# A change to a kernel

A Trainium2 kernel in raw Bass. Each change is traced through the code before it is run; then its result is given, and at the end why.

## The inputs

From the reference program:

~~~python
kernel_name = 'mk_seq_postln_d1_jaxref_r8_f21b35'
~~~

The reference program's inputs, by name, type and shape:

~~~text
L0_attn_x: float32 [8, 512, 128]
L0_attn_Wq: float32 [128, 128]
L0_attn_bq: float32 [128]
L0_attn_Wk: float32 [128, 128]
L0_attn_bk: float32 [128]
L0_attn_Wv: float32 [128, 128]
L0_attn_bv: float32 [128]
L0_attn_Wo: float32 [128, 128]
L0_attn_bo: float32 [128]
L0_ffn_wf: float32 [128, 128]
L0_ffn_uf: float32 [128, 128]
L0_ffn_bf: float32 [128]
L0_ffn_wi: float32 [128, 128]
L0_ffn_ui: float32 [128, 128]
L0_ffn_bi: float32 [128]
L0_ffn_wc: float32 [128, 128]
L0_ffn_uc: float32 [128, 128]
L0_ffn_bc: float32 [128]
L0_ffn_wo: float32 [128, 128]
L0_ffn_uo: float32 [128, 128]
L0_ffn_bo: float32 [128]
L0_ffn_in_c: float32 [128]
~~~

## The kernel

This version passes the check below. Parts that the changes do not touch are left out, as marked.

~~~python
from contextlib import ExitStack
import concourse.bass as bass
from concourse import mybir
ALU = mybir.AluOpType
ACT = mybir.ActivationFunctionType
F32 = mybir.dt.float32
F32R = mybir.dt.float32r
T = 8
N = 512
D = 128
C = N // D
DZ = D + 1
H = C // 2
STEPS = [(0, 0, C), (1, 0, C), (2, 0, C), (3, 0, C), (4, 0, H), (5, 0, H), (4, H, C), (6, 0, H),
         (7, 0, H), (5, H, C), (6, H, C), (7, H, C)]
FULL_PERIODS = 6
UNITS = [(0, 2, 0), (2, 2, 0), (4, 2, 0), (6, 2, 0), (0, 2, H), (2, 2, H), (4, 2, H), (6, 1, H), (7, 1, H)]
DVE_NORM = [1, 1, 2, 2, 2, 3, 0, 2, 2]
IN_PSUM = (6, 7, 8)
SHARED_LN = (0, 6)
BIAS_BY_PE = 4
FIRST_SPLIT = 5
VAR_BY_POOL = (0, 1, 2)
DIRECT = (0, 4)
PRELOADED = (5, 6, 7, 8)
LN_EPS = 1e-5
Z_EPS = 1e-6
WK_T, WQ_T = range(2)
WV, WO_T = range(2)
GATES = 3
BQ, BF, BI, BC, C0, BV = range(6)
COLS = 6
BK_ROW, BOUT_ROW = range(2)
HIGH, LOW, ONE = 0, 32, 64
WARM_UP = 8
def build(nc, x, xt, w_kq, w_vo_in, w_gate, w_out, rows, att_row, out):
    with ExitStack() as ctx:
        def sb(name, shape, dt=F32):
            return ctx.enter_context(nc.sbuf_tensor(name, shape, dt))
        def bank(name):
            return ctx.enter_context(nc.psum_tensor(name, [D, N], F32))
        def sem(name):
            return ctx.enter_context(nc.semaphore(name))
        x_rows = sb("x_rows", [D, T, C, D])
        x_cols = sb("x_cols", [D, T, C, D])
        wkq = sb("wkq", [D, 2 * D + COLS])
        wvo_in = sb("wvo_in", [D, 2, D])
        wgate = sb("wgate", [D, 2 * GATES, D])
        wout = sb("wout", [D, 2, D])
        col = wkq[:, 2 * D:]
        row = sb("row", [LOW + 1, 2, D])
        batt = sb("batt", [D, D])
        bk_wide = sb("bk_wide", [D, D])
        ident = sb("ident", [D, D])
        ones_r = sb("ones_r", [D, D], F32R)
        minus_half = sb("minus_half", [D, C])
        minus_one = sb("minus_one", [D, 1])
        half_b = sb("half_b", [D, 2])
        s0 = sb("s0", [D, 1])
        first_b = sb("first_b", [D, GATES])
        wgate_hi = sb("wgate_hi", [D, 2 * GATES, D], F32R)
        wgate_lo = sb("wgate_lo", [D, 2 * GATES, D], F32R)
        uo_half = sb("uo_half", [D, D])
        bv_wide = sb("bv_wide", [D, D])
        w_vo = sb("w_vo", [D, D])
        bias_z = sb("bias_z", [D, DZ])
        eps_z = sb("eps_z", [D, DZ])
        row_hi = sb("row_hi", [LOW + 1, 2, D], F32R)
        row_parts = sb("row_parts", [D, 2, D], F32R)
        table = sb("table", [D, 1])
        ident_r = sb("ident_r", [D, D], F32R)
        g_hi = sb("g_hi", [D, H * D], F32R)
        g_lo = sb("g_lo", [D, H * D], F32R)
        k_exp = sb("k_exp", [D, 2, C, D])
        k_rows = sb("k_rows", [D, 2, C, D])
        wq_hi = sb("wq_hi", [D, D], F32R)
        wq_lo = sb("wq_lo", [D, D], F32R)
        x_hi = sb("x_hi", [D, N], F32R)
        x_lo = sb("x_lo", [D, N], F32R)
        q_exp = sb("q_exp", [D, 2, N])
# ... lines 81 to 105 left out
        ps_f, ps_i, ps_c = bank("ps_f"), bank("ps_i"), bank("ps_c")
        ps_x1 = bank("ps_x1")
        ps_ctx = ctx.enter_context(nc.psum_tensor("ps_ctx", [D, 2, N], F32))
# ... lines 109 to 129 left out
        y_small_ok = sem("y_small_ok")
        st_ok, var_ok, rstd_ok, x1_ok = sem("st_ok"), sem("var_ok"), sem("rstd_ok"), sem("x1_ok")
        var2_ok, shift_ok = sem("var2_ok"), sem("shift_ok")
        minus_mean1_ok, shift1_ok, x1_act_ok = sem("minus_mean1_ok"), sem("shift1_ok"), sem("x1_act_ok")
        x1t_mm, x1c_ok, x1hi_ok, x1lo_ok = sem("x1t_mm"), sem("x1c_ok"), sem("x1hi_ok"), sem("x1lo_ok")
        f_mm, i_mm, c_mm = sem("f_mm"), sem("i_mm"), sem("c_mm")
        f_ok, i_ok, c_ok = sem("f_ok"), sem("i_ok"), sem("c_ok")
        keep_ok, new_ok, s_ok = sem("keep_ok"), sem("new_ok"), sem("s_ok")
        shi_ok = [sem(f"shi_ok{k}") for k in range(len(STEPS))]
        slo_ok = [sem(f"slo_ok{k}") for k in range(len(STEPS))]
        psum_w_mm = sem("psum_w_mm")
        out_mm, h_ok, w_ok, y2_ok, stored = sem("out_mm"), sem("h_ok"), sem("w_ok"), sem("y2_ok"), sem("stored")
        y2_act_ok = sem("y2_act_ok")
        g_pre_ok = sem("g_pre_ok")
        ident_r_ok, g_mm, g_hi_ok, g_lo_ok = sem("ident_r_ok"), sem("g_mm"), sem("g_hi_ok"), sem("g_lo_ok")
        block = ctx.enter_context(nc.Block())
        def small(a):
            return ps_k[:, 0:DZ] if a == T - 1 else ps_ctx[:, 1, 2 * DZ:3 * DZ]
        def ctx_of(b, half):
            if b < T - 1:
                return ctx_view[:, half]
            tile = ps_q[:, 0:2 * DZ] if half else ps_k[:, DZ:3 * DZ]
            return tile.rearrange("p (c d) -> p c d", d=DZ)
        def second_half(k):
            return STEPS[k][1] == H
        def before_in_bank(k):
            return max((j for j in range(k) if second_half(j) == second_half(k)), default=None)
        def dve_chunks(b):
            return range(H) if b in SHARED_LN else range(C)
        def x1_done(b, c):
            return sum(len(dve_chunks(j)) for j in range(b)) + c + 1
        def x1_low_done(t, c1):
            return t + 2 if t == T - 1 and c1 == C else t + 1
        def mean_of(n, c):
            return stats[:, n, c, 1:2]
        def rows_of(dram, t):
            return dram[t].rearrange("(p c) d -> p c d", c=C)
        def columns(k):
            _, c0, c1 = STEPS[k]
            return slice(c0 * D, c1 * D)
        def step_before(k):
            t, c0, _ = STEPS[k]
            return max(j for j in range(k) if STEPS[j][0] == t - 1 and STEPS[j][1] <= c0 < STEPS[j][2])
        def state(t):
            return s[:, t % 2].rearrange("p c d -> p (c d)")
        def blocks(u):
            t0, nt, c0 = UNITS[u]
            return [(t, c) for t in range(t0, t0 + nt) for c in (c0, c0 + 1)]
        def part_of(tile, u, t_first=0):
            t0, nt, c0 = UNITS[u]
            return tile[:, t_first + t0:t_first + t0 + nt, c0:c0 + H]
        def periods():
            for n in range(FULL_PERIODS):
                yield n + 1, n, n - 1 if n >= 1 else None, n - 2 if n >= 2 else None
        def sum_of(u):
            nt = UNITS[u][1]
            if u in IN_PSUM:
                return unit_bank[u][:, 0:nt * H * D].rearrange("p (t c d) -> p t c d", c=H, d=D)
            return part_of(x1, u)
        def act_norms(units):
            return sum(len(blocks(u)) - DVE_NORM[u] for u in range(units))
        @block.sync
        def _(sp):
            sp.dma_start(x_cols[:, 0], xt[0]).then_inc(x_cols_in[0], 16)
            sp.dma_start(row[:], rows.partition_broadcast(LOW + 1)).then_inc(row_in, 16)
            sp.dma_start(x_rows[:, 0], rows_of(x, 0)).then_inc(x_rows_in[0], 16)
            for t in range(1, T):
                sp.dma_start(x_cols[:, t], xt[t]).then_inc(x_cols_in[t], 16)
                sp.dma_start(x_rows[:, t], rows_of(x, t)).then_inc(x_rows_in[t], 16)
                if t == 1:
                    sp.dma_start(wgate[:], w_gate).then_inc(gate_in, 16)
                    sp.dma_start(bk_wide[:], rows[BK_ROW].partition_broadcast(D)).then_inc(bk_in, 16)
                if t == 3:
                    sp.dma_start(wout[:], w_out).then_inc(out_in, 16)
            for u, (t0, nt, c0) in enumerate(UNITS):
                sp.wait_ge(y2_ok, sum(DVE_NORM[:u + 1]))
                sp.wait_ge(y2_act_ok, act_norms(u + 1))
                sp.dma_start(out[t0:t0 + nt].rearrange("t (p c) d -> p t c d", c=C)[:, :, c0:c0 + H],
                             part_of(x1, u)).then_inc(stored, 16)
            sp.wait_ge(stored, 16 * len(UNITS))
        @block.gpsimd
        def _(pool):
            nc.gpsimd.memset(minus_one[:], -1.0).then_inc(minus_one_ok, 1)
            nc.gpsimd.memset(ident[:], 0.0).then_inc(pool_c, 1)
            nc.gpsimd.memset(minus_half[:], -0.5).then_inc(pool_c, 1)
            pool.wait_ge(pool_c, 2)
            nc.gpsimd.affine_select(out=ident[:], in_=ident[:], compare_op=ALU.not_equal, fill=1.0, base=0,
                                    pattern=[[-1, D]], channel_multiplier=1).then_inc(ident_ok, 1)
            def key_sums(a):
                pool.wait_ge(k_ok, a + 1)
                if a >= 1:
                    pool.wait_ge(k_sum_ok, a)
                nc.gpsimd.tensor_tensor(k_pair[:], k_rows[:, a % 2, 0:C // 2], k_rows[:, a % 2, C // 2:C],
                                        ALU.add).then_inc(k_pair_ok, 1)
                pool.wait_ge(k_pair_ok, a + 1)
                if a >= 2:
                    pool.wait_ge(kvo_mm, a - 1)
                nc.gpsimd.tensor_tensor(k_sum[:, a % 2], k_pair[:, 0], k_pair[:, 1], ALU.add).then_inc(k_sum_ok, 1)
            def reciprocal_root(b):
                pool.wait_ge(var_ok, b + 1)
                nc.gpsimd.tensor_tensor(rstd[:, b], var_eps[:, b], minus_half[:], ALU.pow).then_inc(rstd_ok, 1)
            def first_shift(b):
                pool.wait_ge(minus_mean1_ok, SHARED_LN.index(b) + 1)
                pool.wait_ge(rstd_ok, b + 1)
                nc.gpsimd.tensor_tensor(shift[:, b, H:C], minus_mean[:, b, H:C], rstd[:, b, H:C],
                                        ALU.mult).then_inc(shift1_ok, 1)
            def key_bias():
                pool.wait_ge(bk_in, 16)
                nc.gpsimd.tensor_scalar(bk_wide[:], bk_wide[:], 1.0, None, ALU.add).then_inc(bk_ok, 1)
            def second_variance(u):
                t0, nt, c0 = UNITS[u]
                pool.wait_ge(st_ok, T + u + 1)
                nc.gpsimd.tensor_scalar(part_of(var_eps, u, T), stats[:, T + t0:T + t0 + nt, c0:c0 + H, 2], 1.0 / D,
                                        LN_EPS, ALU.mult, ALU.add).then_inc(var2_ok, 1)
            def second_root(u):
                if u in VAR_BY_POOL:
                    pool.wait_ge(var2_ok, u + 1)
                else:
                    pool.wait_ge(var_ok, T + u - len(VAR_BY_POOL) + 1)
                nt = UNITS[u][1]
                nc.gpsimd.tensor_tensor(part_of(rstd, u, T), part_of(var_eps, u, T),
                                        minus_half[:, 0:nt * H].rearrange("p (t c) -> p t c", c=H),
                                        ALU.pow).then_inc(rstd_ok, 1)
            def state_low(k):
                pool.wait_ge(shi_ok[k], 1)
                t, part = STEPS[k][0], columns(k)
                nc.gpsimd.tensor_tensor(s_lo[:, t % 2, part], state(t)[:, part], s_hi[:, t % 2, part].bitcast(F32),
                                        ALU.subtract).then_inc(slo_ok[k], 1)
            def halve_weights():
                pool.wait_ge(gate_in, 16)
                nc.gpsimd.tensor_scalar(wgate[:, GATES:], wgate[:, GATES:], 0.5, None, ALU.mult).then_inc(halved_ok, 1)
            def halve_out_weight():
                pool.wait_ge(out_in, 16)
                nc.gpsimd.tensor_scalar(uo_half[:], wout[:, 1], 0.5, None, ALU.mult).then_inc(uo_ok, 1)
            key_sums(0)
            for k, a, b, t in periods():
                if t is not None and t >= 1:
                    pool.wait_ge(s_ok, t)
                    key_sums(a)
                    state_low(t - 1)
                if b is not None:
                    reciprocal_root(b)
                    if b in SHARED_LN:
# ... lines 273 to 288 left out
            halve_out_weight()
            for u in range(len(UNITS)):
                if u in VAR_BY_POOL:
                    second_variance(u)
                second_root(u)
        @block.tensor
        def _(pe):
            def warm_up():
                pe.wait_ge(ones_ok, 1)
                for _ in range(WARM_UP):
                    nc.tensor.matmul(ps_f[:], ones_r[:], ones_r[:].unsqueeze(1).to_broadcast([D, C, D]),
                                     start=True, stop=True)
            def keys(a):
# ... lines 302 to 313 left out
                if a >= BIAS_BY_PE:
                    mm.then_inc(k_mm, 1)
                    return
                if a == 0:
                    pe.wait_ge(rows_ok, 1)
                nc.tensor.matmul(ps_k[:], ones_r[:], row_parts[:, BK_ROW].unsqueeze(1).to_broadcast([D, C, D]),
                                 start=False, stop=True, skip_group_check=True).then_inc(k_mm, 1)
            def queries(a):
                if a >= 1:
                    pe.wait_ge(q_relu_ok, a)
                if a >= FIRST_SPLIT:
# ... lines 325 to 330 left out
                    nc.tensor.matmul(ps_q[:], wq_hi[:], x_lo[:], start=False, stop=True,
                                     skip_group_check=True).then_inc(q_mm, 1)
                    return
                nc.tensor.matmul(ps_q[:], wkq[:, WQ_T * D:(WQ_T + 1) * D], x_cols[:, a].rearrange("p c d -> p (c d)"),
                                 start=True, stop=True).then_inc(q_mm, 1)
            def keys_x(a):
                pe.wait_ge(x_rows_in[a], 16)
                pe.wait_ge(k_ok, a + 1)
                if 1 <= a < T - 1:
                    pe.wait_ge(y_small_ok, a)
                for c in range(C):
                    mm = nc.tensor.matmul(small(a)[:, 0:D], x_rows[:, a, c], k_rows[:, a % 2, c],
                                          start=(c == 0), stop=(c == C - 1))
                mm.then_inc(xk_mm, 1)
            def key_values(a):
                if a == 0:
                    pe.wait_ge(bias_z_ok, 1)
                    pe.wait_ge(w_vo_ok, 1)
                pe.wait_ge(k_sum_ok, a + 1)
                pe.wait_ge(xk_ok, a + 1)
                nc.tensor.matmul(small(a), k_sum[:, a % 2], bias_z[:], start=True, stop=False, skip_group_check=True)
                nc.tensor.matmul(small(a)[:, 0:D], xk[:, a % 2], w_vo[:], start=False, stop=True,
                                 skip_group_check=True).then_inc(kvo_mm, 1)
            def context(b):
                pe.wait_ge(q_ok, b + 1)
                pe.wait_ge(kvo_ok, b + 1)
                if 1 <= b < T - 1:
                    pe.wait_ge(y_ok, b)
                for c in range(C):
                    mm = nc.tensor.matmul(ctx_of(b, c // 2)[:, c % 2], q_cols[:, b % 2, c], kvo[:, b % 2],
                                          start=True, stop=True, skip_group_check=True)
                mm.then_inc(ctx_mm, 1)
            def x1_turned(b):
                if b == 0:
                    pe.wait_ge(ident_ok, 1)
                if b >= 1:
                    pe.wait_ge(x1c_ok, b)
                for c in range(C):
                    if c in dve_chunks(b):
                        pe.wait_ge(x1_ok, x1_done(b, c))
                    else:
                        pe.wait_ge(x1_act_ok, SHARED_LN.index(b) * H + c - H + 1)
                    mm = nc.tensor.transpose(ps_x1[:, c * D:(c + 1) * D], x1[:, b, c], ident[:])
                mm.then_inc(x1t_mm, 1)
            gates = [(f_ok, f_mm), (i_ok, i_mm), (c_ok, c_mm)]
            def gate_x_high(g, k):
                ps, used = gate_bank[second_half(k)][g], gates[g][0]
                t, part = STEPS[k][0], columns(k)
                if k == 0:
                    pe.wait_ge(split_lo, 1)
                elif before_in_bank(k) is not None:
                    pe.wait_ge(used, before_in_bank(k) + 1)
                elif g == 0:
                    pe.wait_ge(y_ok, T - 1)
                elif g == 1:
                    pe.wait_ge(y_small_ok, T - 1)
                else:
                    pe.wait_ge(y_ok, T)
                pe.wait_ge(x1hi_ok, t + 1)
# ... lines 390 to 393 left out
            def gate_x_low(g, k):
                ps, done = gate_bank[second_half(k)][g], gates[g][1]
                t, part = STEPS[k][0], columns(k)
                pe.wait_ge(x1lo_ok, x1_low_done(t, STEPS[k][2]))
                mm = nc.tensor.matmul(ps[:, part], wgate_hi[:, g], x1_lo[:, t, part], start=False, stop=(t == 0),
                                      skip_group_check=True)
                if t == 0:
                    mm.then_inc(done, 1)
            def gates_x(k):
                for g in range(GATES):
                    gate_x_high(g, k)
                for g in range(GATES):
                    gate_x_low(g, k)
# ... lines 407 to 419 left out
            def gates_x_high(k):
                for g in range(GATES):
                    gate_x_high(g, k)
            def gates_x_low(k):
                for g in range(GATES):
                    gate_x_low(g, k)
            def gates_s(k):
                for g in range(GATES):
                    gate_s(g, k)
            def out_x(u):
                ps = unit_bank[u]
                first_done = STEPS.index((T - 1, 0, H)) + 1
                if u == 0:
                    pe.wait_ge(out_in, 16)
                    pe.wait_ge(y_small_ok, T)
                if u == 1:
                    pe.wait_ge(f_ok, first_done)
                if u == 2:
                    pe.wait_ge(c_ok, first_done)
                if u == 4:
                    pe.wait_ge(w_ok, 1)
                pe.wait_ge(x1c_ok, T if u >= 3 else UNITS[u][0] + UNITS[u][1])
                if u in PRELOADED:
                    pe.wait_ge(g_pre_ok, PRELOADED.index(u) + 1)
                for j, (t, c) in enumerate(blocks(u)):
                    mm = nc.tensor.matmul(ps[:, j * D:(j + 1) * D], x1_cols[:, t, c], wout[:, 0],
                                          start=(j == 0 and u not in PRELOADED), stop=(u in PRELOADED),
                                          skip_group_check=True)
                if u in PRELOADED:
                    mm.then_inc(out_mm, 1)
                    return
                if u == 0 or u not in DIRECT:
                    return
                out_bias(u)
            def out_bias(u):
                ps, n = unit_bank[u], len(blocks(u))
                nc.tensor.matmul(ps[:, 0:n * D], ones_r[:], row_parts[:, BOUT_ROW].unsqueeze(1).to_broadcast([D, n, D]),
                                 start=False, stop=False, skip_group_check=True)
            def out_s(u):
                ps = unit_bank[u]
                if u == 0:
                    pe.wait_ge(uo_ok, 1)
                pe.wait_ge(s_ok, len(STEPS) if UNITS[u][2] else STEPS.index((T - 1, 0, H)) + 1)
                n = len(blocks(u))
                for j, (_, c) in enumerate(blocks(u)):
                    mm = nc.tensor.matmul(ps[:, j * D:(j + 1) * D], s[:, (T - 1) % 2, c], uo_half[:],
                                          start=False, stop=(j == n - 1), skip_group_check=True)
                mm.then_inc(out_mm, 1)
            def out_g(h):
                ps = g_bank[h]
                if h == 0:
                    pe.wait_ge(i_ok, STEPS.index((T - 1, 0, H)) + 1)
                else:
                    pe.wait_ge(g_lo_ok, 1)
                pe.wait_ge(uo_ok, 1)
                pe.wait_ge(s_ok, len(STEPS) if h else STEPS.index((T - 1, 0, H)) + 1)
                for j in range(H):
                    nc.tensor.matmul(ps[:, j * D:(j + 1) * D], s[:, (T - 1) % 2, h * H + j], uo_half[:],
# ... lines 478 to 480 left out
            def add_g(u):
                ps, nt = unit_bank[u], UNITS[u][1]
                if u == 1:
                    pe.wait_ge(ident_r_ok, 1)
                pe.wait_ge(g_hi_ok, 1)
                nc.tensor.matmul(ps[:, 0:nt * H * D], ident_r[:], g_hi[:].unsqueeze(1).to_broadcast([D, nt, H * D]),
                                 start=False, stop=False, skip_group_check=True)
                pe.wait_ge(g_lo_ok, 1)
                nc.tensor.matmul(ps[:, 0:nt * H * D], ident_r[:], g_lo[:].unsqueeze(1).to_broadcast([D, nt, H * D]),
                                 start=False, stop=True, skip_group_check=True).then_inc(out_mm, 1)
            def add_x1(u):
                t0, nt, c0 = UNITS[u]
                ps = unit_bank[u]
                pe.wait_ge(h_ok, u + 1)
                for j in range(nt):
                    mm = nc.tensor.matmul(ps[:, j * H * D:(j + 1) * H * D], ident[:],
                                          x1[:, t0 + j, c0:c0 + H].rearrange("p c d -> p (c d)"),
                                          start=False, stop=True, skip_group_check=True)
                mm.then_inc(psum_w_mm, 1)
            def setup_attention():
                pe.wait_ge(vo_in, 16)
                nc.tensor.matmul(ps_i[:, 0:D], wvo_in[:, WV], wvo_in[:, WO_T], start=True, stop=True,
                                 skip_group_check=True).then_inc(setup_mm, 1)
                pe.wait_ge(vecs_ok, 1)
                nc.tensor.matmul(ps_x1[:, 0:D], bv_wide[:], wvo_in[:, WO_T], start=True, stop=True,
                                 skip_group_check=True).then_inc(setup_mm, 1)
            def setup_gates():
                pe.wait_ge(halved_ok, 1)
                pe.wait_ge(s0_ok, 1)
                for g in range(GATES):
                    mm = nc.tensor.matmul(ps_c[:, g:g + 1], wgate[:, GATES + g], s0[:],
                                          start=True, stop=True, skip_group_check=True)
                mm.then_inc(setup_mm, 1)
# ... lines 514 to 517 left out
            for k, a, b, t in periods():
# ... lines 519 to 531 left out
                if t == 0:
# ... lines 533 to 539 left out
                    gate_x_low(2, t)
                    context(a)
                    continue
                if t is not None:
                    gates_x(t)
                    keys_x(a)
                    gate_s(0, t)
                key_values(a)
                if a == 1:
                    setup_gates()
                if t is not None:
                    gate_s(1, t)
                    gate_s(2, t)
                context(a)
                if b >= 2:
                    x1_turned(b)
            keys(7)
            queries(7)
            gates_x(4)
            keys_x(6)
            gate_s(0, 4)
            key_values(6)
            keys_x(7)
            gate_s(1, 4)
            gate_s(2, 4)
            context(6)
            key_values(7)
            x1_turned(5)
            context(7)
            gates_x(5)
            gates_s(5)
            gates_x(6)
            gates_s(6)
            x1_turned(6)
            out_x(0)
            gates_x(7)
            gates_s(7)
            x1_turned(7)
            gates_x(9)
            gates_x_high(8)
            out_bias(0)
            gates_x_low(8)
            gates_s(8)
            gates_s(9)
            out_x(1)
            out_s(0)
            out_g(0)
            gates_x(10)
            gates_s(10)
            add_g(1)
            out_x(2)
            add_g(2)
            gates_x(11)
            gates_s(11)
            out_x(3)
            add_g(3)
            out_x(4)
            out_g(1)
            out_s(4)
            out_x(5)
            out_x(6)
            out_x(7)
            out_x(8)
            add_x1(6)
            add_x1(7)
            add_x1(8)
        @block.scalar
        def _(act):
            act.dma_start(wkq[:], w_kq).then_inc(kq_in, 16)
            act.dma_start(wvo_in[:], w_vo_in).then_inc(vo_in, 16)
            act.dma_start(batt[:], att_row.partition_broadcast(D)).then_inc(batt_in, 16)
            act.wait_ge(minus_one_ok, 1)
            nc.scalar.activation(table[:], minus_one[:], ACT.Exp)
            def key_exp(a):
                act.wait_ge(k_mm, a + 1)
                nc.scalar.activation(k_exp[:, a % 2].rearrange("p c d -> p (c d)"), ps_k[:], ACT.Exp,
                                     bias=minus_one[:, 0:1]).then_inc(k_exp_ok, 1)
            def query_exp(a):
                act.wait_ge(q_mm, a + 1)
                nc.scalar.activation(q_exp[:, a % 2], ps_q[:], ACT.Exp, bias=col[:, BQ:BQ + 1]).then_inc(q_exp_ok, 1)
                nc.scalar.activation(q_relu[:, a % 2], ps_q[:], ACT.Relu, bias=col[:, BQ:BQ + 1]).then_inc(q_relu_ok, 1)
            def tanh(g, done, k, made, out_tile, scale, bias, ok):
                ps, part = gate_bank[second_half(k)][g], columns(k)
                act.wait_ge(done, k + 1)
                if k >= 1:
                    act.wait_ge(made, step_before(k) + 1)
                nc.scalar.activation(out_tile[:, part], ps[:, part], ACT.Tanh, bias=bias, scale=scale).then_inc(ok, 1)
            def forget_tanh(k):
                tanh(0, f_mm, k, keep_ok, th_f, 0.5, half_b[:, 0:1] if k else first_b[:, 0:1], f_ok)
            def input_tanh(k):
                tanh(1, i_mm, k, new_ok, th_i, 0.5, half_b[:, 1:2] if k else first_b[:, 1:2], i_ok)
                tanh(2, c_mm, k, new_ok, th_c, 1.0, col[:, BC:BC + 1] if k else first_b[:, 2:3], c_ok)
            def gates_tanh(k):
                forget_tanh(k)
                input_tanh(k)
            def state_high(k):
                act.wait_ge(s_ok, k + 1)
                t, part = STEPS[k][0], columns(k)
                nc.scalar.activation(s_hi[:, t % 2, part], state(t)[:, part], ACT.Copy).then_inc(shi_ok[k], 1)
            def g_high():
                act.wait_ge(g_mm, 1)
                nc.scalar.activation(g_hi[:], g_bank[0], ACT.Copy).then_inc(g_hi_ok, 1)
            def preload(u):
                nt = UNITS[u][1]
                act.wait_ge(g_mm, 2)
                if u == 5:
                    act.wait_ge(w_ok, 2)
                if u == 6:
                    act.wait_ge(w_ok, 3)
                nc.scalar.activation(unit_bank[u][:, 0:nt * H * D].rearrange("p (t m) -> p t m", t=nt),
                                     g_bank[1].unsqueeze(1).to_broadcast([D, nt, H * D]),
                                     ACT.Copy).then_inc(g_pre_ok, 1)
            def out_tanh(u):
                ps, n = unit_bank[u], len(blocks(u)) * D
                act.wait_ge(out_mm, u + 1)
                nc.scalar.activation(ps[:, 0:n], ps[:, 0:n], ACT.Tanh).then_inc(h_ok, 1)
            def normalise(u):
                act.wait_ge(shift_ok, u + 1)
                for t, c in blocks(u)[DVE_NORM[u]:]:
                    nc.scalar.activation(x1[:, t, c], sum_of(u)[:, t - UNITS[u][0], c - UNITS[u][2]], ACT.Identity,
                                         bias=shift[:, t, c:c + 1], scale=rstd[:, T + t, c:c + 1]).then_inc(y2_act_ok, 1)
            def first_normalise(b):
                act.wait_ge(shift1_ok, SHARED_LN.index(b) + 1)
                for c in range(H, C):
                    nc.scalar.activation(x1[:, b, c], x1[:, b, c], ACT.Identity, bias=shift[:, b, c:c + 1],
                                         scale=rstd[:, b, c:c + 1]).then_inc(x1_act_ok, 1)
            def key_bias(a):
                if a == BIAS_BY_PE:
                    act.wait_ge(bk_ok, 1)
                act.wait_ge(k_ok, a)
                nc.scalar.activation(ps_k[:].rearrange("p (c d) -> p c d", d=D),
                                     bk_wide[:].unsqueeze(1).to_broadcast([D, C, D]), ACT.Copy).then_inc(k_bias_ok, 1)
            def x_high(a):
                act.wait_ge(x_cols_in[a], 16)
                if a > FIRST_SPLIT:
                    act.wait_ge(q_mm, a)
                    act.wait_ge(x_lo_ok, a - FIRST_SPLIT)
                nc.scalar.activation(x_hi[:], x_cols[:, a].rearrange("p c d -> p (c d)"),
                                     ACT.Copy).then_inc(x_hi_ok, 1)
            def xk_copy(a):
                act.wait_ge(xk_mm, a + 1)
                nc.scalar.activation(xk[:, a % 2], small(a)[:, 0:D], ACT.Copy).then_inc(xk_ok, 1)
            def x1_high(b):
                act.wait_ge(x1t_mm, b + 1)
                nc.scalar.activation(x1_hi[:, b], ps_x1[:], ACT.Copy).then_inc(x1hi_ok, 1)
            def x1_whole(b):
                act.wait_ge(x1lo_ok, x1_low_done(b, C))
                nc.scalar.activation(x1_cols[:, b].rearrange("p c d -> p (c d)"), ps_x1[:],
                                     ACT.Copy).then_inc(x1c_ok, 1)
            act.wait_ge(kq_in, 16)
            key_exp(0)
            query_exp(0)
            act.wait_ge(setup_mm, 1)
            nc.scalar.activation(w_vo[:], ps_i[:, 0:D], ACT.Copy).then_inc(w_vo_ok, 1)
            act.wait_ge(ident_ok, 1)
            nc.scalar.activation(ident_r[:], ident[:], ACT.Copy).then_inc(ident_r_ok, 1)
            nc.scalar.activation(wq_hi[:], wkq[:, WQ_T * D:(WQ_T + 1) * D], ACT.Copy).then_inc(wq_hi_ok, 1)
            for k, a, b, t in periods():
                if a == 0:
                    xk_copy(a)
                key_exp(k)
                if a == 1:
                    xk_copy(a)
                    act.wait_ge(halved_ok, 1)
                    nc.scalar.activation(wgate_hi[:, GATES:2 * GATES], wgate[:, GATES:2 * GATES],
                                         ACT.Copy).then_inc(split_hi, 1)
                if t is not None and t >= 1:
                    state_high(t - 1)
                if t is not None:
                    x1_whole(t)
                if a == 2:
                    xk_copy(a)
                query_exp(k)
                if b == 0:
                    first_normalise(b)
                if a == 0:
                    act.wait_ge(gate_in, 16)
                    nc.scalar.activation(wgate_hi[:, 0:GATES], wgate[:, 0:GATES], ACT.Copy).then_inc(split_hi, 1)
                if k + 1 >= FIRST_SPLIT:
                    x_high(k + 1)
                if a > 2:
                    xk_copy(a)
                if t is not None:
                    forget_tanh(t)
                    key_bias(k + 1)
                    input_tanh(t)
                if b is not None:
                    x1_high(b)
            key_exp(7)
            state_high(3)
            x1_whole(4)
            query_exp(7)
            xk_copy(6)
            forget_tanh(4)
            xk_copy(7)
            input_tanh(4)
            x1_high(5)
            state_high(4)
            x1_whole(5)
            gates_tanh(5)
            first_normalise(6)
            x1_high(6)
            state_high(5)
            gates_tanh(6)
            x1_whole(6)
            gates_tanh(7)
            x1_high(7)
            state_high(7)
            state_high(6)
            gates_tanh(8)
            x1_whole(7)
            gates_tanh(9)
            out_tanh(0)
            state_high(9)
            g_high()
            gates_tanh(10)
            out_tanh(1)
            state_high(10)
            out_tanh(2)
            normalise(0)
            gates_tanh(11)
            out_tanh(3)
            normalise(1)
            preload(5)
            out_tanh(4)
            preload(6)
            out_tanh(5)
            preload(7)
            preload(8)
            out_tanh(6)
            normalise(2)
            out_tanh(7)
            out_tanh(8)
            normalise(3)
            normalise(4)
            normalise(5)
            normalise(6)
        @block.vector
        def _(dve):
            def setup():
                nc.vector.memset(ones_r[:].bitcast(F32), 1.0).then_inc(ones_ok, 1)
                nc.vector.memset(row_parts[:].bitcast(F32), 0.0).then_inc(dve_c, 1)
                nc.vector.memset(bias_z[:], 1.0).then_inc(dve_c, 1)
                nc.vector.memset(eps_z[:], Z_EPS).then_inc(dve_c, 1)
                dve.wait_ge(dve_c, 3)
                nc.vector.memset(row_parts[ONE:ONE + 1, BK_ROW].bitcast(F32), 1.0).then_inc(dve_c, 1)
                dve.wait_ge(dve_c, 4)
                dve.wait_ge(row_in, 16)
                nc.vector.tensor_copy(row_hi[LOW:LOW + 1], row[LOW:LOW + 1]).then_inc(dve_c, 1)
                nc.vector.tensor_copy(row_parts[HIGH:HIGH + 1], row[HIGH:HIGH + 1]).then_inc(dve_c, 1)
                dve.wait_ge(dve_c, 6)
                nc.vector.tensor_tensor(row_parts[LOW:LOW + 1], row[LOW:LOW + 1], row_hi[LOW:LOW + 1].bitcast(F32),
                                        ALU.subtract).then_inc(rows_ok, 1)
                dve.wait_ge(kq_in, 16)
                dve.wait_ge(ones_ok, 1)
                nc.vector.tensor_scalar(bv_wide[:], ones_r[:].bitcast(F32), col[:, BV:BV + 1], None,
                                        ALU.mult).then_inc(vecs_ok, 1)
                nc.vector.tensor_scalar(half_b[:], col[:, BF:BI + 1], 0.5, None, ALU.mult).then_inc(dve_c, 1)
                nc.vector.tensor_scalar(s0[:], col[:, C0:C0 + 1], 2.0, None, ALU.mult).then_inc(s0_ok, 1)
            def setup_products():
                dve.wait_ge(batt_in, 16)
                nc.vector.tensor_scalar(eps_z[:, 0:D], batt[:], Z_EPS, None, ALU.mult).then_inc(eps_z_ok, 1)
                dve.wait_ge(setup_mm, 2)
                nc.vector.tensor_tensor(bias_z[:, 0:D], ps_x1[:, 0:D], batt[:], ALU.add).then_inc(bias_z_ok, 1)
            def first_biases():
                dve.wait_ge(setup_mm, 3)
                nc.vector.tensor_tensor(first_b[:], ps_c[:, 0:GATES], col[:, BF:BC + 1], ALU.add).then_inc(first_b_ok, 1)
                dve.wait_ge(first_b_ok, 1)
                nc.vector.tensor_scalar(first_b[:, 0:2], first_b[:, 0:2], 0.5, None, ALU.mult).then_inc(first_b_ok, 1)
            def split_low():
                dve.wait_ge(split_hi, 1)
                nc.vector.tensor_tensor(wgate_lo[:, 0:GATES], wgate[:, 0:GATES], wgate_hi[:, 0:GATES].bitcast(F32),
                                        ALU.subtract).then_inc(split_lo, 1)
            def split_state_low():
                dve.wait_ge(split_hi, 2)
                nc.vector.tensor_tensor(wgate_lo[:, GATES:], wgate[:, GATES:], wgate_hi[:, GATES:].bitcast(F32),
                                        ALU.subtract).then_inc(split_s_lo, 1)
            def statistics(b):
                for c in range(0, C, 2):
                    st = nc.vector.bn_stats(stats[:, b, c:c + 2].rearrange("p c m -> p (c m)"),
                                            x1[:, b, c:c + 2].rearrange("p c d -> p d c"))
                st.then_inc(st_ok, 1)
            def variance(b):
                dve.wait_ge(st_ok, b + 1)
                nc.vector.tensor_scalar(var_eps[:, b], stats[:, b, :, 2], 1.0 / D, LN_EPS, ALU.mult,
                                        ALU.add).then_inc(var_ok, 1)
                if b in SHARED_LN:
                    nc.vector.tensor_scalar(minus_mean[:, b, H:C], stats[:, b, H:C, 1], -1.0, None,
                                            ALU.mult).then_inc(minus_mean1_ok, 1)
            def normalise(b):
                dve.wait_ge(rstd_ok, b + 1)
                for c in dve_chunks(b):
                    nc.vector.tensor_scalar(x1[:, b, c], x1[:, b, c], mean_of(b, c), rstd[:, b, c:c + 1],
                                            ALU.subtract, ALU.mult).then_inc(x1_ok, 1)
            def reciprocal_z(b):
                dve.wait_ge(ctx_mm, b + 1)
                if b < T - 1:
                    nc.vector.reciprocal(z_inv[:, b % 2].rearrange("p (b c) -> p b c", c=2),
                                         ctx_view[:, :, :, D]).then_inc(z_ok, 1)
                    return
                for half in range(2):
                    nc.vector.reciprocal(z_inv[:, b % 2, half * H:half * H + H], ctx_of(b, half)[:, :, D]).then_inc(z_ok, 1)
            def residual(b, chunks, done):
                dve.wait_ge(z_ok, b + 1 if b < T - 1 else T + 1)
                for c in chunks:
                    ins = nc.vector.scalar_tensor_tensor(x1[:, b, c], ctx_of(b, c // 2)[:, c % 2, 0:D],
                                                         z_inv[:, b % 2, c:c + 1], x_rows[:, b, c, 0:D], ALU.mult, ALU.add)
                ins.then_inc(done, 1)
            def x1_low(b, c0=0, c1=C):
                dve.wait_ge(x1hi_ok, b + 1)
                part = slice(c0 * D, c1 * D)
                nc.vector.tensor_tensor(x1_lo[:, b, part], ps_x1[:, part], x1_hi[:, b, part].bitcast(F32),
                                        ALU.subtract).then_inc(x1lo_ok, 1)
            def key_max(a):
                dve.wait_ge(k_exp_ok, a + 1)
                nc.vector.scalar_tensor_tensor(k_rows[:, a % 2], k_exp[:, a % 2], 1.0,
                                               ps_k[:].rearrange("p (c d) -> p c d", d=D), ALU.min,
                                               ALU.max).then_inc(k_ok, 1)
            def kept_state(k):
                t, part = STEPS[k][0], columns(k)
                dve.wait_ge(f_ok, k + 1)
                if t == 0:
                    nc.vector.tensor_scalar(keep[:], th_f[:], 1.0, s0[:, 0:1], ALU.add, ALU.mult).then_inc(keep_ok, 1)
                else:
                    nc.vector.scalar_tensor_tensor(keep[:, part], th_f[:, part], 1.0, state(t - 1)[:, part],
                                                   ALU.add, ALU.mult).then_inc(keep_ok, 1)
            def new_state(k):
                part = columns(k)
                dve.wait_ge(i_ok, k + 1)
                dve.wait_ge(c_ok, k + 1)
                nc.vector.scalar_tensor_tensor(new[:, part], th_i[:, part], 1.0, th_c[:, part],
                                               ALU.add, ALU.mult).then_inc(new_ok, 1)
            def next_state(k):
                t, part = STEPS[k][0], columns(k)
                dve.wait_ge(keep_ok, k + 1)
                dve.wait_ge(new_ok, k + 1)
                nc.vector.scalar_tensor_tensor(state(t)[:, part], keep[:, part], 0.5, new[:, part],
                                               ALU.mult, ALU.add).then_inc(s_ok, 1)
            def step(k):
                kept_state(k)
                new_state(k)
                next_state(k)
            def state_low(k):
                dve.wait_ge(shi_ok[k], 1)
                t, part = STEPS[k][0], columns(k)
                nc.vector.tensor_tensor(s_lo[:, t % 2, part], state(t)[:, part], s_hi[:, t % 2, part].bitcast(F32),
                                        ALU.subtract).then_inc(slo_ok[k], 1)
            def attention_end(b):
                residual(b, range(H, C), y_small_ok)
                residual(b, range(H), y_ok)
                dve.wait_ge(y_ok, b + 1)
                dve.wait_ge(y_small_ok, b + 1)
                statistics(b)
                variance(b)
            def x_low(a):
                dve.wait_ge(x_hi_ok, a - FIRST_SPLIT + 1)
                if a > FIRST_SPLIT:
                    dve.wait_ge(q_mm, a)
                nc.vector.tensor_tensor(x_lo[:], x_cols[:, a].rearrange("p c d -> p (c d)"), x_hi[:].bitcast(F32),
                                        ALU.subtract).then_inc(x_lo_ok, 1)
            def query_sum(a):
                dve.wait_ge(q_exp_ok, a + 1)
                dve.wait_ge(q_relu_ok, a + 1)
                nc.vector.scalar_tensor_tensor(q_cols[:, a % 2].rearrange("p c d -> p (c d)"), q_exp[:, a % 2], 1.0,
                                               q_relu[:, a % 2], ALU.min, ALU.add).then_inc(q_ok, 1)
            def key_values(a):
                if a == 0:
                    dve.wait_ge(eps_z_ok, 1)
                dve.wait_ge(kvo_mm, a + 1)
                nc.vector.tensor_tensor(kvo[:, a % 2], small(a), eps_z[:], ALU.add).then_inc(kvo_ok, 1)
# ... lines 910 to 916 left out
            for k, a, b, t in periods():
# ... lines 918 to 923 left out
                if b == 1:
# ... lines 925 to 930 left out
                    variance(b)
                else:
                    attention_end(b)
                if a == 1:
# ... lines 935 to 943 left out
                if a > 2:
                    key_values(a)
                normalise(b)
                if a == 1:
                    split_low()
                    first_biases()
                    query_sum(k)
                if t is not None:
                    kept_state(t)
                    new_state(t)
# ... lines 954 to 959 left out
            query_sum(7)
            key_values(6)
            normalise(5)
            kept_state(4)
            new_state(4)
            reciprocal_z(6)
            key_values(7)
            next_state(4)
            residual(6, range(H, C), y_small_ok)
            x1_low(5)
            residual(6, range(H), y_ok)
            dve.wait_ge(y_ok, 7)
            dve.wait_ge(y_small_ok, 7)
            statistics(6)
            variance(6)
            reciprocal_z(7)
            residual(7, range(H), y_ok)
            residual(7, range(H, C), y_small_ok)
            normalise(6)
            dve.wait_ge(y_ok, 8)
            dve.wait_ge(y_small_ok, 8)
            statistics(7)
            variance(7)
            step(5)
            x1_low(6)
            state_low(5)
            normalise(7)
            step(6)
            step(7)
            x1_low(7, 0, H)
            state_low(7)
            x1_low(7, H, C)
            def g_low():
                dve.wait_ge(g_hi_ok, 1)
                nc.vector.tensor_tensor(g_lo[:], g_bank[0], g_hi[:].bitcast(F32), ALU.subtract).then_inc(g_lo_ok, 1)
            def second_residual(u):
                t0, nt, c0 = UNITS[u]
                dve.wait_ge(h_ok, u + 1)
                nc.vector.tensor_tensor(part_of(x1, u), part_of(x1, u),
                                        unit_bank[u][:, 0:nt * H * D].rearrange("p (t c d) -> p t c d", c=H, d=D),
                                        ALU.add).then_inc(w_ok, 1)
            def second_statistics(u):
                t0, nt, c0 = UNITS[u]
                if u in IN_PSUM:
                    dve.wait_ge(psum_w_mm, IN_PSUM.index(u) + 1)
                else:
                    dve.wait_ge(w_ok, u + 1)
                for t in range(t0, t0 + nt):
                    st = nc.vector.bn_stats(stats[:, T + t, c0:c0 + H].rearrange("p c m -> p (c m)"),
                                            sum_of(u)[:, t - t0].rearrange("p c d -> p d c"))
                st.then_inc(st_ok, 1)
            def second_variance(u):
                t0, nt, c0 = UNITS[u]
                dve.wait_ge(st_ok, T + u + 1)
                nc.vector.tensor_scalar(part_of(var_eps, u, T), stats[:, T + t0:T + t0 + nt, c0:c0 + H, 2], 1.0 / D,
                                        LN_EPS, ALU.mult, ALU.add).then_inc(var_ok, 1)
            def second_shift(u):
                t0, nt, c0 = UNITS[u]
                dve.wait_ge(rstd_ok, T + u + 1)
                nc.vector.scalar_tensor_tensor(part_of(shift, u), stats[:, T + t0:T + t0 + nt, c0:c0 + H, 1], -1.0,
                                               part_of(rstd, u, T), ALU.mult, ALU.mult).then_inc(shift_ok, 1)
            def second_normalise(u):
                dve.wait_ge(rstd_ok, T + u + 1)
                for t, c in blocks(u)[:DVE_NORM[u]]:
                    nc.vector.tensor_scalar(x1[:, t, c], sum_of(u)[:, t - UNITS[u][0], c - UNITS[u][2]], mean_of(T + t, c),
                                            rstd[:, T + t, c:c + 1], ALU.subtract, ALU.mult).then_inc(y2_ok, 1)
            step(8)
            step(9)
            second_residual(0)
            state_low(9)
            g_low()
            second_statistics(0)
            step(10)
            second_residual(1)
            state_low(10)
            second_shift(0)
            second_statistics(1)
            second_residual(2)
            second_normalise(0)
            step(11)
            second_shift(1)
            second_statistics(2)
            second_normalise(1)
            second_residual(3)
            second_statistics(3)
            second_variance(3)
            second_shift(2)
            second_normalise(2)
            second_residual(4)
            second_statistics(4)
            second_variance(4)
            second_shift(3)
            second_normalise(3)
            for u in range(5, len(UNITS)):
                if u not in IN_PSUM:
                    second_residual(u)
                second_statistics(u)
                second_variance(u)
                if DVE_NORM[u - 1] < len(blocks(u - 1)):
                    second_shift(u - 1)
                second_normalise(u - 1)
            second_normalise(len(UNITS) - 1)
def kernel(**inputs):
    import numpy as np
    import concourse.bacc as bacc
    from concourse.bass_utils import run_bass_kernel_spmd
    i = {name.removeprefix("L0_"): np.asarray(a) for name, a in inputs.items()}
    x = np.ascontiguousarray(i["attn_x"])
    xt = np.ascontiguousarray(x.reshape(T, D, C, D).transpose(0, 3, 2, 1))
    def packed(*mats):
        return np.ascontiguousarray(np.stack(mats, axis=1))
    cols = packed(i["attn_bq"], i["ffn_bf"], i["ffn_bi"], i["ffn_bc"], i["ffn_in_c"], i["attn_bv"])
    arrays = {
        "x": x,
        "xt": xt,
        "w_kq": np.ascontiguousarray(np.concatenate([i["attn_Wk"].T, i["attn_Wq"].T, cols], axis=1)),
        "w_vo_in": packed(i["attn_Wv"], i["attn_Wo"].T),
        "w_gate": packed(*(i["ffn_" + n].T for n in ("wf", "wi", "wc", "uf", "ui", "uc"))),
        "w_out": packed(i["ffn_wo"].T, i["ffn_uo"].T),
        "rows": np.ascontiguousarray(np.stack([i["attn_bk"], i["ffn_bo"]])),
        "att_row": i["attn_bo"],
    }
    nc = bacc.Bacc("TRN2", target_bir_lowering=False, num_devices=1)
    aps = [nc.dram_tensor(n, a.shape, F32, kind="ExternalInput").ap() for n, a in arrays.items()]
    out = nc.dram_tensor("out", (T, N, D), F32, kind="ExternalOutput").ap()
    build(nc, *aps, out)
    return run_bass_kernel_spmd(nc, [arrays], core_ids=[0]).results[0]["out"]
~~~

## The check

Each version is built for the chip and then run in the instruction-level simulator with its race detector on. The run must end, and the outputs must be finite and agree with the reference within bounds. A version can fail by a data race, a semaphore race, a deadlock, NaN or inf, wrong values, a read of memory that it has not written, or a refusal by the build. The simulator fills memory that was never written with NaN and refuses most reads of bytes that still belong to an earlier tile.

## Change 1, to the kernel above

~~~diff
--- before.py
+++ after.py
@@ -15,8 +15,8 @@
          (7, 0, H), (5, H, C), (6, H, C), (7, H, C)]
 FULL_PERIODS = 6
 UNITS = [(0, 2, 0), (2, 2, 0), (4, 2, 0), (6, 2, 0), (0, 2, H), (2, 2, H), (4, 2, H), (6, 1, H), (7, 1, H)]
-DVE_NORM = [1, 1, 2, 2, 2, 3, 0, 2, 2]
-IN_PSUM = (6, 7, 8)
+DVE_NORM = [1, 1, 2, 2, 2, 0, 4, 0, 2]
+IN_PSUM = (5, 6, 7, 8)
 SHARED_LN = (0, 6)
 BIAS_BY_PE = 4
 FIRST_SPLIT = 5
@@ -188,6 +188,8 @@
             return part_of(x1, u)
         def act_norms(units):
             return sum(len(blocks(u)) - DVE_NORM[u] for u in range(units))
+        def shifts(u):
+            return sum(DVE_NORM[v] < len(blocks(v)) for v in range(u + 1))
         @block.sync
         def _(sp):
             sp.dma_start(x_cols[:, 0], xt[0]).then_inc(x_cols_in[0], 16)
@@ -598,6 +600,7 @@
             out_s(4)
             out_x(5)
             out_x(6)
+            add_x1(5)
             out_x(7)
             out_x(8)
             add_x1(6)
@@ -654,7 +657,7 @@
                 act.wait_ge(out_mm, u + 1)
                 nc.scalar.activation(ps[:, 0:n], ps[:, 0:n], ACT.Tanh).then_inc(h_ok, 1)
             def normalise(u):
-                act.wait_ge(shift_ok, u + 1)
+                act.wait_ge(shift_ok, shifts(u))
                 for t, c in blocks(u)[DVE_NORM[u]:]:
                     nc.scalar.activation(x1[:, t, c], sum_of(u)[:, t - UNITS[u][0], c - UNITS[u][2]], ACT.Identity,
                                          bias=shift[:, t, c:c + 1], scale=rstd[:, T + t, c:c + 1]).then_inc(y2_act_ok, 1)
@@ -773,7 +776,7 @@
             normalise(3)
             normalise(4)
             normalise(5)
-            normalise(6)
+            normalise(7)
         @block.vector
         def _(dve):
             def setup():
@@ -1018,9 +1021,9 @@
                 dve.wait_ge(rstd_ok, T + u + 1)
                 nc.vector.scalar_tensor_tensor(part_of(shift, u), stats[:, T + t0:T + t0 + nt, c0:c0 + H, 1], -1.0,
                                                part_of(rstd, u, T), ALU.mult, ALU.mult).then_inc(shift_ok, 1)
-            def second_normalise(u):
+            def second_normalise(u, j0=0, j1=None):
                 dve.wait_ge(rstd_ok, T + u + 1)
-                for t, c in blocks(u)[:DVE_NORM[u]]:
+                for t, c in blocks(u)[j0:DVE_NORM[u] if j1 is None else j1]:
                     nc.vector.tensor_scalar(x1[:, t, c], sum_of(u)[:, t - UNITS[u][0], c - UNITS[u][2]], mean_of(T + t, c),
                                             rstd[:, T + t, c:c + 1], ALU.subtract, ALU.mult).then_inc(y2_ok, 1)
             step(8)
@@ -1050,15 +1053,21 @@
             second_variance(4)
             second_shift(3)
             second_normalise(3)
-            for u in range(5, len(UNITS)):
-                if u not in IN_PSUM:
-                    second_residual(u)
-                second_statistics(u)
-                second_variance(u)
-                if DVE_NORM[u - 1] < len(blocks(u - 1)):
-                    second_shift(u - 1)
-                second_normalise(u - 1)
-            second_normalise(len(UNITS) - 1)
+            second_statistics(5)
+            second_variance(5)
+            second_shift(4)
+            second_normalise(4)
+            second_statistics(6)
+            second_variance(6)
+            second_shift(5)
+            second_statistics(7)
+            second_variance(7)
+            second_statistics(8)
+            second_variance(8)
+            second_normalise(6, 0, 2)
+            second_shift(7)
+            second_normalise(6, 2, 4)
+            second_normalise(8)
 def kernel(**inputs):
     import numpy as np
     import concourse.bacc as bacc
~~~

### Trace

1. The hunks.
- `DVE_NORM` becomes `[1, 1, 2, 2, 2, 0, 4, 0, 2]` and unit 5 joins `IN_PSUM`. This touches `sum_of`, `act_norms`, the store waits on `y2_ok` and `y2_act_ok`, `psum_w_mm` and `w_ok`.
- New helper `shifts(u)`: a count for `shift_ok`.
- PE: `add_x1(5)` after `out_x(6)`; touches `unit_bank[5]`, `x1`, `h_ok`, `psum_w_mm`.
- ACT `normalise` waits on `shifts(u)` instead of `u + 1`.
- ACT: `normalise(6)` becomes `normalise(7)`.
- DVE `second_normalise` takes a block range.
- DVE tail unrolled; `second_residual(5)` is gone.

`gate_s`, `gate_x_high`, `keys`, `out_g`, `queries` are partly left out, and the definitions of `unit_bank` and `g_bank` are not among the printed lines.

2. Counts. Units 0 to 6 have 4 blocks, units 7 and 8 have 2. ACT's share per unit is 3, 3, 2, 2, 2, 4, 0, 2, 0.
- `shifts(u)` for u = 0..8 is 1, 2, 3, 4, 5, 6, 6, 7, 7. DVE issues shifts for units 0, 1, 2, 3, 4, 5, 7. `normalise(5)` waits 6 and `normalise(7)` waits 7; both match.
- Store waits on `y2_ok`: 1, 2, 4, 6, 8, 8, 12, 12, 14. DVE increments in order: unit 0 (1), 1 (2), 2 (4), 3 (6), 4 (8), 6 (10, then 12), 8 (14).
- Store waits on `y2_act_ok`: 3, 6, 8, 10, 12, 16, 16, 18, 18. ACT gives 3, 6, 8, 10, 12, 16 (unit 5), 18 (unit 7).

Every target is reached, each semaphore has one incrementing engine, and all 32 blocks are normalised exactly once.

3. `w_ok` after the removal. Increments now come from residuals 0 to 4, a total of 5. The waits are `out_x(4)` at 1, `preload(5)` at 2, `preload(6)` at 3 and `second_statistics(u)` at `u + 1` for u up to 4. None asks for 6. The removed block also carried `dve.wait_ge(h_ok, 6)`; it is replaced by `add_x1(5)` waiting `h_ok >= 6` and DVE waiting `psum_w_mm`.

4. `psum_w_mm`, `var_ok`, `rstd_ok`. PE increments in the order 5, 6, 7, 8, giving 1 to 4, and `IN_PSUM.index(u) + 1` gives 1 to 4. Pool's `second_root(u)` waits `var_ok >= T + u - 2`: 11 for u = 5, 14 for u = 8. DVE's variances of units 3 to 8 take it from 9 to 14 in order. `second_statistics` order 5, 6, 7, 8 keeps `st_ok` at `T + u + 1`. `second_shift(7)` waits `rstd_ok >= 16`, after `second_variance(8)` on DVE. The values agree.

5. Does `add_x1(5)` close a cycle? It blocks PE until `h_ok >= 6`, that is `out_tanh(5)`, which waits `out_mm >= 6` from `out_x(5)`, earlier on PE. Behind it, `out_x(7)` and `out_x(8)` wait `g_pre_ok` 3 and 4. ACT's `preload(7)` and `preload(8)` wait only `g_mm >= 2`. `out_tanh(6)` needs `out_x(6)`, which stands before `add_x1(5)`. `normalise(2)` needs `second_shift(2)`, which comes before the tail. `out_tanh(7)` and `out_tanh(8)` stand before `normalise(3)` on ACT, so DVE's `second_statistics(8)` (needing `add_x1(8)`, `h_ok >= 9`) does not depend on any DVE work after `second_shift(2)`. No deadlock follows.

6. Does `add_x1(5)` accumulate? It runs with `start=False` onto columns 0:512 after ACT's in-place tanh. The Trainium skill, page "PSUM — Partial Sum Buffer", states that ACT and DVE writes leave the written-bits alone and that any matmul write sets them on its columns. `out_x(5)` wrote `ps[:, j * D:(j + 1) * D]` for j = 0..3, so all bits are set unless a `start=True` matmul hits that bank in between. Between the two stands only `out_x(6)`, whose `start=(j == 0 and u not in PRELOADED)` is false. The sum is tanh plus `x1`, as the residual computed. The output is 512 fp32 columns in two matmuls of 256, legal. Its read of `x1[:, 2:4, H:C]` precedes ACT's overwrite through `psum_w_mm`, `st_ok`, `var_ok`, `rstd_ok`, `shift_ok`.

7. Lifetime of unit 5's bank. Before, its last reader was `second_residual(5)`; now it is ACT's `normalise(5)`. Could a later unit write that bank? The later PSUM writers are `preload(7)`, `preload(8)`, `out_x(7)`, `out_x(8)` and the `add_x1` calls. In the passing code the preloads wait on nothing but `g_mm` and stand right after `out_tanh(5)`, with no wait on `w_ok >= 6`; a shared address range would have overwritten the tanh before the residual read it. `preload(6)` comes before `out_tanh(5)`, so unit 6 cannot alias it either. Unit 5 fills 512 columns, a whole bank when it starts at column 0. The longer life is safe.

8. Readers of unit 5's bank. DVE's `second_statistics(5)` reads after `psum_w_mm >= 1`. ACT's four reads come after `shift_ok >= 6`, and `second_shift(5)` follows `rstd_ok >= 14`, which follows `st_ok >= 14`. With `DVE_NORM[5] = 0`, `second_normalise(5)` is no longer called. One engine at a time touches the bank. Unit 6 is the mirror case: `second_statistics(6)` and both `second_normalise(6, ...)` calls are on DVE, with no ACT reader left after `out_tanh(6)`.

9. Units 7 and 8. ACT's `normalise(7)` now reads `unit_bank[7][:, 0:256]` after `shift_ok >= 7`. `second_shift(7)` is issued after `second_statistics(8)` and after `dve.wait_ge(st_ok, 17)` in `second_variance(8)`, so all statistics reads and `add_x1(8)` are complete by then. The remaining concurrent PSUM reader is `second_normalise(8)` on DVE, reading `unit_bank[8][:, 0:256]`; nothing orders it against `normalise(7)`. The same skill page states that two engines reading one bank and quadrant collide even at disjoint columns. Do units 7 and 8 share a bank? Each uses only half a bank, so space alone does not exclude it. The passing code tests it: `add_x1(8)` on PE waits only `h_ok >= 9`, while DVE's `second_statistics(7)` starts at `psum_w_mm` from `add_x1(7)`. These two are unordered, a PE write and a DVE read, and they passed the detector. Likewise `out_x(8)` against `out_tanh(7)`. A shared bank would have conflicted there, so the printed waits imply separate banks. The same argument separates 6 from 7: `add_x1(7)` was unordered against `second_statistics(6)`.

10. `shift` for unit 7. `part_of(shift, 7)` is `shift[:, 6, 2:4]`, newly written by `second_shift(7)`. Earlier, Pool's `first_shift(6)` wrote `shift[:, 6, H:C]` and ACT's `first_normalise(6)` read it. Is the overwrite ordered? `first_normalise(6)` increments `x1_act_ok`, which PE's `x1_turned(6)` waits on; PE's later `add_x1` increments `psum_w_mm`, which DVE waits on before `second_shift(7)`. The chain closes it. Its inputs, `stats[:, 14, 2:4, 1]` and `rstd[:, 14, 2:4]`, are covered by `rstd_ok >= 16`.

11. Weighing. Counts match, no cycle exists, the accumulation is valid, and the new `shift` write is ordered. The riskiest new access is ACT's read of `unit_bank[7]` beside DVE's `second_normalise(8)`. It is closed by inference from `add_x1(8)`'s single wait, `pe.wait_ge(h_ok, u + 1)`, since the bank map is unseen. The version is expected to pass.

Verdict before the run: it passes the check (chance of passing: 85 in 100).

### Result

The version passed the check. It also gave the right result on a Trainium2 chip.

## Why change 1 passed

A near version failed with a data race:

~~~text
PsumBankConflict: PSUM bank conflict (core 0): DVE READ(ps_f) and the earlier Activation READ(ps_f) both use PSUM bank 2, partitions 0-31, and nothing orders them: the earlier instruction is Activation instruction #142 and engine DVE is only synchronized with Activation instructions through #136.
Prior Instruction I-1334 : ACT Activation out=[dt.float32@x1_set+1920:[[4096, 128], [1, 128]]] in=[dt.float32@ps_f_set+384:[[512, 128], [1, 128]], dt.float32@shift_set+15:[[32, 128], [1, 1]], dt.float32@rstd_set+47:[[64, 128], [1, 1]], 0] func=ActivationFunctionType.Identity  update:S[y2_act_ok]++1
[cut]
~~~

From that version to this one:

~~~diff
--- before.py
+++ after.py
@@ -16,5 +16,5 @@
 FULL_PERIODS = 6
 UNITS = [(0, 2, 0), (2, 2, 0), (4, 2, 0), (6, 2, 0), (0, 2, H), (2, 2, H), (4, 2, H), (6, 1, H), (7, 1, H)]
-DVE_NORM = [1, 1, 2, 2, 2, 2, 0, 2, 2]
+DVE_NORM = [1, 1, 2, 2, 2, 0, 4, 0, 2]
 IN_PSUM = (5, 6, 7, 8)
 SHARED_LN = (0, 6)
@@ -189,4 +189,6 @@
         def act_norms(units):
             return sum(len(blocks(u)) - DVE_NORM[u] for u in range(units))
+        def shifts(u):
+            return sum(DVE_NORM[v] < len(blocks(v)) for v in range(u + 1))
         @block.sync
         def _(sp):
@@ -656,5 +658,5 @@
                 nc.scalar.activation(ps[:, 0:n], ps[:, 0:n], ACT.Tanh).then_inc(h_ok, 1)
             def normalise(u):
-                act.wait_ge(shift_ok, u + 1)
+                act.wait_ge(shift_ok, shifts(u))
                 for t, c in blocks(u)[DVE_NORM[u]:]:
                     nc.scalar.activation(x1[:, t, c], sum_of(u)[:, t - UNITS[u][0], c - UNITS[u][2]], ACT.Identity,
@@ -775,5 +777,5 @@
             normalise(4)
             normalise(5)
-            normalise(6)
+            normalise(7)
         @block.vector
         def _(dve):
@@ -1020,7 +1022,7 @@
                 nc.vector.scalar_tensor_tensor(part_of(shift, u), stats[:, T + t0:T + t0 + nt, c0:c0 + H, 1], -1.0,
                                                part_of(rstd, u, T), ALU.mult, ALU.mult).then_inc(shift_ok, 1)
-            def second_normalise(u):
+            def second_normalise(u, j0=0, j1=None):
                 dve.wait_ge(rstd_ok, T + u + 1)
-                for t, c in blocks(u)[:DVE_NORM[u]]:
+                for t, c in blocks(u)[j0:DVE_NORM[u] if j1 is None else j1]:
                     nc.vector.tensor_scalar(x1[:, t, c], sum_of(u)[:, t - UNITS[u][0], c - UNITS[u][2]], mean_of(T + t, c),
                                             rstd[:, T + t, c:c + 1], ALU.subtract, ALU.mult).then_inc(y2_ok, 1)
@@ -1063,7 +1065,7 @@
             second_statistics(8)
             second_variance(8)
-            second_shift(6)
-            second_normalise(5)
-            second_normalise(7)
+            second_normalise(6, 0, 2)
+            second_shift(7)
+            second_normalise(6, 2, 4)
             second_normalise(8)
 def kernel(**inputs):
~~~

The risk was moving unit 5 into `IN_PSUM`. After that, `sum_of(5)` reads a PSUM bank, not `x1`. The Trainium skill, page "PSUM — Partial Sum Buffer", states that two engines on one bank and quadrant collide, even read against read at disjoint columns. The message applies the same rule.

In the near version `DVE_NORM[5]` is 2, so unit 5's four blocks are split between DVE and ACT. I-1334 writes `x1_set+1920` (t = 3, c = 3) from `ps_f_set+384`, the last block of ACT's `normalise(5)`, so unit 5 lives in `ps_f`. The DVE instruction is cut from the message, but `second_statistics(5)` is ordered before ACT's reads through `shift_ok`, so the read left is `second_normalise(5)`, which waits only on `rstd_ok`. DVE's synchronisation through #136 fits `out_tanh(8)`, six ACT instructions before #142.

This version sets `DVE_NORM[5]` to 0 and drops `second_normalise(5)`. DVE's only read of unit 5's sums in the bank is `second_statistics(5)`, which precedes ACT's four reads through `st_ok` and `rstd_ok` at 14 and `shift_ok` at 6. Units 6, 7 and 8 also have one normalising engine each (4, 0, 2).

The original kernel split unit 5 too, 3 and 1. There unit 5 was outside `IN_PSUM`, so both engines read disjoint blocks of `x1` in SBUF.

The trace in hindsight. Step 9 is false where it calls `second_normalise(8)` "the remaining concurrent PSUM reader": `second_normalise(6, 2, 4)` also follows `second_shift(7)` on DVE, and nothing orders it against `normalise(7)`. The step's last sentence, which separates the banks of units 6 and 7, covers that pair, so the conclusion stands. Step 7's list of later PSUM writers is incomplete: ACT's `out_tanh(6)`, `out_tanh(7)` and `out_tanh(8)` also write PSUM, each in its own unit's bank. Step 8 decided it: "With `DVE_NORM[5] = 0`, `second_normalise(5)` is no longer called", which removes the conflict the near version hit. Step 11 ranked unit 7 beside unit 8 as the riskiest access, but the near run shows the fault at unit 5's bank. Steps 7 and 9 rested on the left-out `unit_bank` map and inferred separate banks from unordered accesses in the passing code. The message settles that unit 5 sits in `ps_f`. The pass shows the detector found no conflict between `normalise(7)` and `second_normalise(8)`; the banks of units 7 and 8 stay unprinted.

To carry over. When a unit's sum moves from SBUF into a PSUM bank, recheck any split of its blocks between VectorE and ScalarE. Disjoint columns of one bank and quadrant still collide, so one engine takes all the blocks or a semaphore orders the two.
